# A change to a kernel

A Trainium2 kernel in raw Bass. Each change is traced through the code before it is run; then its result is given, and at the end why.

## The inputs

From the reference program:

~~~python
kernel_name = 'mk_xattn_ffn_d2_seqx_r8_1f18a5'
~~~

The reference program's inputs, by name, type and shape:

~~~text
x: float32 [8, 128, 128]
ctx_768: float32 [8, 128, 96]
L0_xattn_Wq: float32 [128, 128]
L0_xattn_bq: float32 [128]
L0_xattn_Wkv: float32 [256, 96]
L0_xattn_bkv: float32 [256]
L0_xattn_Wo: float32 [128, 128]
L0_xattn_bo: float32 [128]
L0_ffn_router_w: float32 [8, 128]
L0_ffn_expert_fc: float32 [8, 128, 512]
L0_ffn_expert_proj: float32 [8, 128, 512]
L1_xattn_Wq: float32 [128, 128]
L1_xattn_bq: float32 [128]
L1_xattn_Wk: float32 [96, 128]
L1_xattn_bk: float32 [128]
L1_xattn_Wv: float32 [96, 128]
L1_xattn_bv: float32 [128]
L1_xattn_Wo: float32 [128, 128]
L1_xattn_bo: float32 [128]
L1_ffn_Wg: float32 [128, 8]
L1_ffn_bg: float32 [8]
L1_ffn_W1: float32 [8, 128, 256]
L1_ffn_b1: float32 [8, 256]
L1_ffn_W2: float32 [8, 256, 128]
L1_ffn_b2: float32 [8, 128]
~~~

## The kernel

This version passes the check below. Parts that the changes do not touch are left out, as marked.

~~~python
import concourse.bass as bass
from concourse import mybir
from contextlib import ExitStack
import math
B, L, D = 8, 128, 128
M, DC = 128, 96
H, DH = 16, 8
E = 8
F0, F1 = 4 * D, 2 * D
N = B * L
P = 128
C0, C1 = F0 // P, F1 // P
HB = B // 2
HT = (N // 2 + E * (P - 1)) // P
TILES = 2 * HT
XS_PARTS = [(0, 2), (2, 6), (6, HT)]
SCALE = float(DH) ** -0.5
# ... lines 18 to 21 left out
STEPS = 2 * B + LAG + 3
PTR = 8
TRR = 4
FLOOR = 2.0 ** -96
FLOOR_SHIFT = -CLAMP + 96 * math.log(2.0) / SCALE
# ... lines 27 to 33 stand in the diff
    at, out = 0, {}
    for name, n in sizes.items():
        out[name] = (at, at + n)
        at += n
    return out, at
A_AT, A_N = columns(A_COLS)
R_AT, R_N = columns(R_COLS)
def build(nc, x_in, ctx_in, wa_in, wr_in, fc_in, proj_in, w1_in, w2_in, b2_in, out):
# ... lines 42 to 44 left out
    slots_x = [nc.dram_tensor(f"slots_x{h}", (HT * P, D + 1), fp32, kind="Internal").ap() for h in range(2)]
    moe_y = [nc.dram_tensor(f"moe_y{h}", (HB * L + HT * P, D), fp32, kind="Internal").ap() for h in range(2)]
    ctx = ExitStack()
    with ctx:
        def sb(name, shape, dt=fp32):
            return ctx.enter_context(nc.sbuf_tensor(name, shape, dt))
        def sem(name):
            return ctx.enter_context(nc.semaphore(name))
        ident = sb("ident", [P, P])
        ones_bf = sb("ones_bf", [P, P], bf16)
# ... lines 55 to 61 stand in the diff
        full_at = sb("full_at", [P, HB])
        tile_at = sb("tile_at", [P, HT])
        wa = sb("wa", [P, A_N])
        wr = sb("wr", [P, R_N])
        ctxT = sb("ctxT", [DC, B * M])
        fc = sb("fc", [P, E, F0])
        proj = sb("proj", [P, E, C0, D])
        w1 = fc[:].rearrange("p e f -> p (e f)")[:, 0:E * (F1 + C1)].rearrange("p (e f) -> p e f", e=E)
        w2 = proj[:].rearrange("p e c d -> p (e c d)")[:, 0:E * C1 * D].rearrange("p (e c d) -> p e c d", e=E, c=C1)
        b2 = sb("b2", [E, D])
        def wcol(layer, name):
            if layer == 0 and name in A_AT:
                lo, hi = A_AT[name]
                return wa[:, lo:hi]
            lo, hi = R_AT[name + str(layer) if name in ("wo", "bo") else name]
            return wr[:, lo:hi]
        xr = sb("xr", [P, B, D])
        xn = sb("xn", [P, B, D + 1])
        xT = sb("xT", [P, N])
        q4 = sb("q4", [P, 4, N])
        k4 = sb("k4", [P, 4, N])
        vaug = sb("vaug", [P, B, H, 32])
        work = sb("work", [P, 4096])
        work2 = sb("work2", [P, 2048])
        mx = sb("mx", [P, B, H])
        mT = sb("mT", [H, TRR, L])
        PT = sb("PT", [P, PTR, 512])
        osb = sb("osb", [P, 2, 256])
        rc = sb("rc", [P, 2, H])
        att = sb("att", [P, 2, D])
        OT = sb("OT", [P, B, L])
        stats = sb("stats", [P, B, 6])
# ... lines 94 to 103 stand in the diff
        lgm = sb("lgm", [P, B])
        eq = sb("eq", [P, B, E])
        gsb = sb("gsb", [P, B + 1])
        oh = sb("oh", [P, B, E], bf16)
# ... lines 108 to 116 left out
        xs = sb("xs", [P, TILES, D + 1])
        tok_i = sb("tok_i", [P, TILES], i32)
        xsT = sb("xsT", [P, 2, P])
        fcb = work[:, 2048:3072].rearrange("p (t f) -> p t f", t=2)
# ... lines 121 to 126 stand in the diff
        m1 = sb("m1", [P, B])
        m2 = sb("m2", [P, B])
        gsum = sb("gsum", [P, B])
        gates = sb("gates", [P, B, E])
        gT = sb("gT", [E, B, L])
        hT = work2[:].rearrange("p (h c n) -> p h c n", h=2, c=C1)
        ps = ctx.enter_context(nc.psum_tensor("ps", [P, 8, 512], fp32))
        s_x, s_ctx, s_wa, s_wq, s_wr = sem("s_x"), sem("s_ctx"), sem("s_wa"), sem("s_wq"), sem("s_wr")
        s_fc, s_b2, s_zero = sem("s_fc"), sem("s_b2"), sem("s_zero")
        s_w12 = [sem(f"s_w12_{e}") for e in range(E)]
# ... lines 137 to 142 stand in the diff
        k_ps, k_sb, v_ps, v_sb, q_ps, q_sb = (sem(n) for n in ("k_ps", "k_sb", "v_ps", "v_sb", "q_ps", "q_sb"))
        guard_in, guard_cnt, guard_tot, guard_sb, nan_known, ot_guarded = (
            sem(n) for n in ("guard_in", "guard_cnt", "guard_tot", "guard_sb", "nan_known", "ot_guarded"))
        s_ps, s_top, top_clip, m_ps, m_sb = (sem(n) for n in ("s_ps", "s_top", "top_clip", "m_ps", "m_sb"))
        t_row = [sem(f"t_row{i}") for i in range(TRR)]
        st_ps, p_clamp = sem("st_ps"), sem("p_clamp")
        o_ps, o_sb, t_ps, att_sb, a_ps, ot_sb, y_ps = (
            sem(n) for n in ("o_ps", "o_sb", "t_ps", "att_sb", "a_ps", "ot_sb", "y_ps"))
        lg_ps, oh_rdy, cum_ps, slot_rdy, eid_rdy = (
            sem(n) for n in ("lg_ps", "oh_rdy", "cum_ps", "slot_rdy", "eid_rdy"))
        xsT_ps, xsT_sb, fc_rdy, h_ps, h_relu, h_sq, yt_ps, yt_sb = (
            sem(n) for n in ("xsT_ps", "xsT_sb", "fc_rdy", "h_ps", "h_relu", "h_sq", "yt_ps", "yt_sb"))
        lg1_ps, lg1_sub, lg1_exp, gates_rdy, gT_ps, gT_sb, b2_ps, b2_added = (
            sem(n) for n in ("lg1_ps", "lg1_sub", "lg1_exp", "gates_rdy", "gT_ps", "gT_sb", "b2_ps", "b2_added"))
        up_ps, hT_rdy, dn_ps, x_exp = (sem(n) for n in ("up_ps", "hT_rdy", "dn_ps", "x_exp"))
        s_out = sem("s_out")
        xs_in = [[sem(f"xs_in{h}_{i}") for i in range(len(XS_PARTS))] for h in range(2)]
        b_done = sem("b_done")
        y_out = [[sem(f"y_out{h}_{i}") for i in range(YR)] for h in range(2)]
        tok_rdy, tok_base = sem("tok_rdy"), sem("tok_base")
        gathered = [sem(f"gathered{h}") for h in range(2)]
# ... lines 164 to 169 left out
        O_DONE = {2 * b + 7: b for b in range(5)}
        O_DONE.update({16: 5, 18: 6, 20: 7})
        O_T = {2 * b + 8: b for b in range(5)}
        O_T.update({17: 5, 19: 6, 21: 7})
# ... lines 174 to 184 stand in the diff
        GT_BANK = (6, 7)
        UP_BANK = ((3, 4), (5, 0))
        DN_BANK = (1, 2)
        ROUTE = 0
        H_BANK, XT_BANK, Y_BANK = (3, 4), 5, 1
        RING = [{}, {}]
        for layer in range(2):
# ... lines 192 to 199 stand in the diff
                    RING[layer]["st", 2 * m + 1] = len(RING[layer])
                if layer == 0:
                    for i in Q_STEP.get(n, ()):
                        RING[0]["q", i] = len(RING[0])
                if layer == 1 and n == 6:
                    RING[1]["ln"] = len(RING[1])
        ring_at = lambda layer, what: 3 + RING[layer][what] % 3
        ring_no = lambda layer, what: len(RING[0]) * layer + RING[layer][what] + 1
# ... lines 208 to 210 left out
        def _(sp):
            sp.dma_start(ctxT[:], ctx_in).then_inc(s_ctx, 16)
            sp.dma_start(wa[:, 0:A_FIRST], wa_in[:, 0:A_FIRST]).then_inc(s_wa, 16)
            sp.dma_start(wa[:, A_FIRST:A_N], wa_in[:, A_FIRST:A_N]).then_inc(s_wq, 16)
            sp.dma_start(wr[:], wr_in).then_inc(s_wr, 16)
            sp.dma_start(proj[:], proj_in).then_inc(s_fc, 16)
            sp.dma_start(b2[:], b2_in).then_inc(s_b2, 16)
            sp.wait_ge(pool_const, CONSTS)
            sp.wait_ge(tok_base, 1)
            for h in range(2):
                sp.dma_start(slots_x[h].rearrange("(t p) d -> p t d", p=P),
                             xs[:, HT * h:HT * h + HT, :]).then_inc(s_zero, 16)
            sp.dma_start(fc[:], fc_in).then_inc(s_fc, 16)
            def shift_rows(layer):
                for b in range(B):
                    sp.wait_ge(m_sb, BB(layer, b))
# ... lines 227 to 236 stand in the diff
                    sp.dma_start(xs[:, HT * h + lo:HT * h + hi, :],
                                 slots_x[h].rearrange("(t p) d -> p t d", p=P)[:, lo:hi, :]).then_inc(xs_in[h][i], 16)
            def outputs_in(h):
                for i in range(YR):
                    sp.wait_ge(y_out[h][i], 16 * ((HT + YR - 1 - i) // YR))
                sp.dma_start(yg[:, HB * h:HB * h + HB, :],
                             moe_y[h][0:HB * L, :].rearrange("(b p) d -> p b d", p=P)).then_inc(gathered[h], 16)
# ... lines 244 to 249 stand in the diff
            shift_rows(1)
            expert_weights(E - 1)
            for half in range(2):
                sp.wait_ge(x_exp, E * (half + 1))
                sp.dma_start(out.rearrange("(b t) d -> t b d", t=L)[:, 4 * half:4 * half + 4, :],
                             xr[:, 4 * half:4 * half + 4, :]).then_inc(s_out, 16)
            sp.wait_ge(s_out, 32)
        @block.gpsimd
        def _(pool):
# ... lines 259 to 267 left out
            nc.gpsimd.memset(xs[:, :, 0:D], 0.0).then_inc(pool_const, 1)
# ... lines 269 to 274 left out
            nc.gpsimd.iota(xs[:, :, D].rearrange("p (h t) -> p h t", h=2), pattern=[[0, 2], [P, HT]], base=HB * L,
                           channel_multiplier=1, allow_small_or_imprecise_dtypes=True).then_inc(tok_base, 1)
            nc.gpsimd.iota(xn[:, :, D].rearrange("p (h b) -> p h b", h=2), pattern=[[0, 2], [L, HB]], base=0,
                           channel_multiplier=1, allow_small_or_imprecise_dtypes=True)
            link(nc.gpsimd.memset(earlier[:], float(P)))
            nc.gpsimd.affine_select(out=earlier[:], in_=earlier[:], pattern=[[1, E], [-1, E], [0, HB]],
                                    compare_op=ALU.is_gt, fill=0.0, base=0, channel_multiplier=0).then_inc(pool_const, 1)
# ... lines 282 to 287 stand in the diff
                nc.gpsimd.tensor_tensor(rstd[:, sl], ve[:, sl], minus_half[:, sl], ALU.pow).then_inc(ln_rstd, 1)
            def add_bo(layer, half):
                pool.wait_ge(s_wr, 16)
                pool.wait_ge(ln_norm, 4 * layer + half + 1)
                sl = slice(4 * half, 4 * half + 4)
                nc.gpsimd.tensor_tensor(xr[:, sl, :], xr[:, sl, :],
                                        wcol(layer, "bo").unsqueeze(1).to_broadcast([P, 4, D]),
# ... lines 295 to 325 left out
            for j in range(4 * B):
# ... lines 327 to 334 left out
                pool.wait_ge(b_done, ring_no(1, ("st", j)))
# ... lines 336 to 338 left out
        def _(act):
# ... lines 340 to 345 left out
            def ln_evac(k, half):
                act.wait_ge(ln_tr, 2 * k + half + 1)
                if k == 1 and half == 0:
                    act.wait_ge(q_ps, 8)
# ... lines 350 to 356 stand in the diff
                act.wait_ge(ln_tr, 6)
                act.wait_ge(lg_ps, 2)
                nc.scalar.activation(xT[:, 512:1024], ps[:, ring_at(1, "ln"), :], ACT.Copy).then_inc(b_done, 1)
            def keys_evac(layer, i):
# ... lines 361 to 368 stand in the diff
                dst = vaug[:].rearrange("p b (c j g) x -> p (b c) j g x", c=2, j=2)
                for j in range(2):
                    ins = nc.scalar.activation(dst[:, 8 * half:8 * half + 8, j, :, 8 * j:8 * j + 8],
                                               src[:, :, :, 8 * j:8 * j + 8], ACT.Copy)
                ins.then_inc(v_sb, 1)
            def queries_evac(layer, i):
# ... lines 375 to 387 stand in the diff
            def attention(layer):
                def exp(j):
                    act.wait_ge(st_ps, SB(layer, j))
                    if SB(layer, j) > PTR:
                        act.wait_ge(o_ps, SB(layer, j) - PTR)
                    nc.scalar.activation(PT[:, j % PTR, :], ps[:, ring_at(layer, ("st", j)), :], ACT.Exp,
                                         scale=SCALE).then_inc(b_done, 1)
                def top_evac(b):
# ... lines 396 to 398 left out
                    nc.scalar.activation(mT[:, b % TRR, :], ps[0:H, 7, 384:512], ACT.Copy).then_inc(m_sb, 1)
                def o_evac(b):
                    act.wait_ge(o_ps, SB(layer, 4 * b + 3))
                    if layer * B + b >= 2:
                        act.wait_ge(t_ps, layer * B + b - 1)
                    nc.scalar.activation(osb[:, b % 2, :], ps[:, 6, 0:256], ACT.Copy).then_inc(o_sb, 1)
# ... lines 405 to 412 stand in the diff
                        top_evac(n // 2 - 1)
                    if 0 <= m < 2 * B:
                        exp(2 * m + 1)
                    if layer == 0 and n < 2:
                        keys_evac(0, 4 + 2 * n)
                        keys_evac(0, 5 + 2 * n)
                    if layer == 0 and n == 2:
                        ln_evac(0, 1)
                    if layer == 0:
                        for i in Q_STEP.get(n, ()):
                            queries_evac_ring(0, i)
                    if layer == 1 and n == 6:
                        ln_evac_ring()
                    if layer == 1 and n == 11:
                        guard_evac()
                    if n in O_DONE:
                        o_evac(O_DONE[n])
# ... lines 430 to 440 stand in the diff
                        gate_exp(0)
            def gate_exp(half):
                act.wait_ge(lg1_sub, half + 1)
                sl = slice(4 * half, 4 * half + 4)
                nc.scalar.activation(pr[:, sl, :], lg[:, sl, :], ACT.Exp, scale=1.0 / TEMP).then_inc(lg1_exp, 1)
            act.wait_ge(s_wa, 16)
            act.wait_ge(dve_const, 1)
            for i in range(4):
                keys_evac(0, i)
            ln_evac(0, 0)
            for i in range(4):
                queries_evac(0, i)
            attention(0)
            def fc_copy(t):
                expert = act.value_load(eid[0:1, t:t + 1], min_val=0, max_val=E - 1)
                if t >= 2:
# ... lines 457 to 467 stand in the diff
            ln_evac(1, 1)
            for t in range(TILES):
                act.wait_ge(h_ps, t + 1)
                if t >= 2:
                    act.wait_ge(h_sq, t - 1)
                nc.scalar.activation(hr[:, t % 2, :], ps[:, H_BANK[t % 2], :], ACT.Relu).then_inc(h_relu, 1)
                if t + 2 == HT:
                    act.wait_ge(eid_rdy, 2)
                if t + 2 < TILES:
# ... lines 477 to 484 stand in the diff
                nc.scalar.activation(gT[:, 4 * half:4 * half + 4, :].rearrange("p b l -> p (b l)"),
                                     ps[0:E, GT_BANK[half], :], ACT.Copy).then_inc(gT_sb, 1)
            for idx in range(2 * E):
                e = idx % E
                act.wait_ge(s_w12[e], 32)
                for c in range(C1):
# ... lines 491 to 493 left out
                    nc.scalar.activation(hT[:, idx % 2, c, :], ps[:, UP_BANK[idx % 2][c], :], ACT.Gelu,
                                         bias=w1[:, e, F1 + c:F1 + c + 1]).then_inc(hT_rdy, 1)
# ... lines 496 to 504 left out
        def _(dve):
# ... lines 506 to 520 left out
            def ln_normalise(k, half):
# ... lines 522 to 526 left out
                for b in range(4 * half, 4 * half + 4):
                    ins = nc.vector.tensor_scalar(xn[:, b, 0:D], xr[:, b, :], mv[:, b, 0:1], rstd[:, b:b + 1],
                                                  ALU.subtract, ALU.mult)
                ins.then_inc(ln_norm, 1)
            def v_evac(half):
                dve.wait_ge(v_ps, half + 1)
                src = ps[:, V_BANK[0][half], :].rearrange("p (q g x) -> p q g x", g=4, x=16)
                dst = vaug[:].rearrange("p b (c j g) x -> p (b c) j g x", c=2, j=2)
                for j in range(2):
                    ins = nc.vector.tensor_copy(dst[:, 8 * half:8 * half + 8, j, :, 8 * j:8 * j + 8],
                                                src[:, :, :, 8 * j:8 * j + 8])
                ins.then_inc(v_sb, 1)
            def attention(layer):
                def tops(j):
                    dve.wait_ge(s_ps, SB(layer, j))
                    b, g = divmod(j, 4)
# ... lines 543 to 547 left out
                def norm(n, b):
# ... lines 549 to 555 left out
                    nc.vector.tensor_tensor(
                        att[:, b % 2, :].rearrange("p (q j d) -> p q j d", j=2, d=DH),
                        t[:, :, 0:16].rearrange("p q (j d) -> p q j d", d=DH),
                        rc[:, b % 2, :].rearrange("p (q j) -> p q j", j=2).unsqueeze(3).to_broadcast([P, 8, 2, DH]),
                        ALU.mult).then_inc(att_sb, 1)
                def ot(n, b):
# ... lines 562 to 564 left out
                    ins = nc.vector.tensor_scalar(OT[:, b, :], ps[:, 7, 256:384], wcol(layer, "bv"), None, ALU.add)
# ... lines 566 to 578 left out
                for n in range(STEPS):
# ... lines 580 to 593 left out
                    b, odd = divmod(n, 2)
# ... lines 595 to 617 left out
                    gate_probs(0)
                    gate_tops(0)
                    gate_values(0)
                add_and_stats(1)
# ... lines 622 to 628 stand in the diff
                dve.wait_ge(guard_sb, 1)
                nc.vector.tensor_scalar(vmean[:], gsb[:, 0:B], 1.0 / M, wcol(1, "bv"), ALU.mult, ALU.add).then_inc(nan_known, 1)
                nc.vector.tensor_scalar(nan_any[:], gsb[:, B:B + 1], 0.5, None, ALU.is_gt).then_inc(nan_known, 1)
                dve.wait_ge(nan_known, 2)
            def tokens(h):
                for i in range(len(XS_PARTS)):
                    dve.wait_ge(xs_in[h][i], 16)
                nc.vector.tensor_copy(tok_i[:, HT * h:HT * h + HT], xs[:, HT * h:HT * h + HT, D]).then_inc(tok_rdy, 1)
# ... lines 637 to 647 left out
            def gate_logits(half):
                sl = slice(4 * half, 4 * half + 4)
                dve.wait_ge(lg1_ps, half + 1)
                link(nc.vector.tensor_tensor(lg[:, sl, :], ps[:, LG_BANK[half], 0:32].rearrange("p (b e) -> p b e", e=E),
                                             wcol(1, "bg").unsqueeze(1).to_broadcast([P, 4, E]), ALU.add))
                link(nc.vector.tensor_reduce(m1[:, sl], lg[:, sl, :], axis=AX, op=ALU.max))
                nc.vector.tensor_tensor(lg[:, sl, :], lg[:, sl, :], m1[:, sl].unsqueeze(2).to_broadcast([P, 4, E]),
                                        ALU.subtract).then_inc(lg1_sub, 1)
# ... lines 656 to 694 left out
            def place_experts(h):
# ... lines 696 to 699 left out
                nc.vector.tensor_scalar(eid[:, ts], eid_f[:, ts], 1.0, None, ALU.subtract).then_inc(eid_rdy, 1)
# ... lines 701 to 703 left out
            link(nc.vector.memset(vaug[:], 0.0))
            va = vaug[:].rearrange("p b (c j g) x -> p (b c) j g x", c=2, j=2)
            for j in range(2):
                nc.vector.memset(va[:, :, j, :, 16 + j:17 + j], 1.0)
# ... lines 708 to 714 stand in the diff
            dve.wait_ge(s_wa, 16)
            dve.wait_ge(s_ctx, 16)
            ln_normalise(0, 0)
# ... lines 718 to 725 stand in the diff
                if t >= 2:
                    dve.wait_ge(h_ps, t - 1)
                nc.vector.tensor_copy(xsT[:, t % 2, :], ps[:, XT_BANK, 0:P]).then_inc(xsT_sb, 1)
            def y_evac(t):
                dve.wait_ge(yt_ps, t + 1)
                if t >= YR:
                    h, at = divmod(t - YR, HT)
                    dve.wait_ge(y_out[h][at % YR], 16 * (at // YR + 1))
                nc.vector.tensor_copy(ys[:, t % YR, :], ps[:, Y_BANK, 0:D]).then_inc(yt_sb, 1)
# ... lines 735 to 762 left out
            for idx in range(2 * E):
                half, e = divmod(idx, E)
# ... lines 765 to 783 left out
                if idx in (6, 12):
                    dve.wait_ge(b2_ps, idx // 6)
                    dve.wait_ge(x_exp, idx + 1)
                    sl = slice(4 * half, 4 * half + 4)
                    link(nc.vector.tensor_tensor(xr[:, sl, :], ps[:, GT_BANK[half], :].rearrange("p (b d) -> p b d", d=D),
                                                 xr[:, sl, :], ALU.add))
        @block.tensor
# ... lines 791 to 797 stand in the diff
                for i in range(4):
                    b = 4 * half + i
                    ins = mm(ps[:, V_BANK[layer][half], 128 * i:128 * i + 128], ctxT[:, M * b:M * b + M],
                             wcol(layer, "wv")[0:DC, :], start=True, stop=True)
                ins.then_inc(v_ps, 1)
            def ln_transpose(k, half):
                pe.wait_ge(ln_norm, 2 * k + half + 1)
                for i in range(4):
# ... lines 806 to 812 stand in the diff
                   start=True, stop=True).then_inc(q_ps, 1)
            def second_half(layer, n):
                if layer == 0 and n == 0:
                    pe.wait_ge(ln_xT, 1)
                    k_proj(0, 4)
                    pe.wait_ge(q_sb, 1)
                    k_proj(0, 5)
                if layer == 0 and n == 1:
                    pe.wait_ge(q_sb, 2)
                    k_proj(0, 6)
                    pe.wait_ge(q_sb, 4)
                    k_proj(0, 7)
                if layer == 0 and n == 2:
                    pe.wait_ge(k_sb, 5)
                    ln_transpose(0, 1)
                    pe.wait_ge(k_sb, 6)
                    v_proj(0, 0)
                if layer == 0 and n == 3:
                    pe.wait_ge(k_sb, 7)
                    v_proj(0, 1)
                if layer == 0:
                    for i in Q_STEP.get(n, ()):
                        query(0, i)
                if layer == 1 and n == 6:
                    pe.wait_ge(b_done, ring_no(1, "ln") - 3)
                    pe.wait_ge(ln_norm, 6)
                    for i in range(4):
                        ins = nc.tensor.transpose(ps[:, ring_at(1, "ln"), 128 * i:128 * i + 128], xn[:, 4 + i, 0:D], ident[:])
                    ins.then_inc(ln_tr, 1)
            def query(layer, i):
                pe.wait_ge(b_done, ring_no(layer, ("q", i)) - 3)
                mm(ps[:, ring_at(layer, ("q", i)), :], wcol(layer, "wq")[:, P * (i - 4):P * (i - 4) + P], xT[:, 512:1024],
# ... lines 845 to 861 stand in the diff
                        pe.wait_ge(s_top, SB(layer, 2 * n - 2))
                def scores_t(m):
                    b, u = divmod(m, 2)
                    if m == 0 and layer == 0:
                        pe.wait_ge(k_sb, 8)
                        pe.wait_ge(ln_xT, 2)
                        pe.wait_ge(v_sb, 1)
                    if u == 0:
                        pe.wait_ge(t_row[b % TRR], 16 * ((BB(layer, b) - 1) // TRR + 1))
                    if ring_no(layer, ("st", 2 * m + 1)) > 3:
                        pe.wait_ge(b_done, ring_no(layer, ("st", 2 * m + 1)) - 3)
                def score(n, i, k):
                    b, u = divmod(n, 2)
                    r = 32 * (2 * u + i)
                    ins = mm(ps[:, S_BANK(layer, 2 * n + i), P * k:P * k + P], q4[r:r + 32, k, L * b:L * b + L],
                             k4[r:r + 32, k, M * b:M * b + M], start=True, stop=True, tile_position=(r, 0))
                    if k == 3:
                        ins.then_inc(s_ps, 1)
                def score_t(m, i, k):
                    b, u = divmod(m, 2)
                    r = 32 * ((2 * u + i) ^ FLIP)
                    ins = mm(ps[:, ring_at(layer, ("st", 2 * m + i)), P * k:P * k + P], k4[r:r + 32, k, M * b:M * b + M],
                             q4[r:r + 32, k, L * b:L * b + L], start=True, stop=True, tile_position=(r, 0))
                    if k == 3:
                        ins.then_inc(st_ps, 1)
                def top_transpose(b):
                    if layer == 0:
# ... lines 889 to 896 stand in the diff
                        pe.wait_ge(ot_sb, BB(layer, 3))
                    nc.tensor.transpose(ps[0:H, 7, 384:512], mx[:, b, :], ident[:]).then_inc(m_ps, 1)
                def values(j):
                    b, at = divmod(j, 4)
                    g = at ^ FLIP
                    c, first = g // 2, g % 2 == 0
                    if layer == 0:
                        pe.wait_ge(b_done, ring_no(0, ("st", j)))
                    else:
                        pe.wait_ge(p_clamp, j + 1)
                    if at == 0:
                        if b % 4 == 0:
                            pe.wait_ge(v_sb, 2 * layer + 2)
                        if b > 0:
                            pe.wait_ge(o_sb, BB(layer, b - 1))
                    for k in range(4):
                        ins = mm(ps[32 * k:32 * k + 32, 6, 128 * c:128 * c + 128], vaug[:, b, 4 * g + k, :],
# ... lines 914 to 931 left out
                        if b > 0:
                            pe.wait_ge(ot_sb, BB(layer, b - 1))
                    nc.tensor.transpose(ps[:, 7, 256:384], att[:, b % 2, :], ident[:]).then_inc(a_ps, 1)
                def out_proj(half):
# ... lines 936 to 942 stand in the diff
                        pe.wait_ge(ot_guarded, half + 1)
                    for i in range(4):
                        ins = mm(ps[:, y_bank(layer, half), 128 * i:128 * i + 128], OT[:, 4 * half + i, :], wcol(layer, "wo"),
                                 start=True, stop=True)
                    ins.then_inc(y_ps, 1)
                for n in range(STEPS):
# ... lines 949 to 973 left out
                    for u in VALUE_UNITS.get(n, ()):
                        values(2 * u)
                        values(2 * u + 1)
                    if layer == 1 and n == 11:
                        pe.wait_ge(guard_in, 1)
                        pe.wait_ge(guard_cnt, 1)
                        mm(ps[:, 6, 256:256 + B], wcol(1, "wv")[0:DC, :], ctxsum[:], start=True, stop=True)
                        mm(ps[:, 6, 256 + B:256 + B + 1], ones[:], nan_rows[:], start=True, stop=True).then_inc(guard_tot, 1)
                    if n in O_T and not grouped(n):
                        o_transpose(n, O_T[n])
                    if layer == 0 and n == 16:
# ... lines 985 to 1004 stand in the diff
                    if layer == 1 and n == 20:
                        pe.wait_ge(s_top, SB(1, 4 * B - 1))
                        gate_scores(0)
                    if layer == 1 and n == 21:
# ... lines 1009 to 1012 left out
            def gate_scores(half):
                pe.wait_ge(ln_xT, XT_NO(3, half))
                for i in range(4):
                    b = 4 * half + i
                    ins = mm(ps[:, LG_BANK[half], E * i:E * i + E], xT[:, L * b:L * b + L], wcol(1, "wg"), start=True, stop=True)
                ins.then_inc(lg1_ps, 1)
            def expert_up(idx):
                half, e = divmod(idx, E)
                if idx == 0:
                    pe.wait_ge(b_done, ring_no(1, ("st", 4 * B - 1)))
# ... lines 1023 to 1026 left out
                for c in range(C1):
                    mm(ps[:, UP_BANK[idx % 2][c], :], w1[:, e, P * c:P * c + P], xT[:, 512 * half:512 * half + 512],
                       start=True, stop=True).then_inc(up_ps, 1)
            def expert_down(idx):
# ... lines 1031 to 1036 left out
                for i in range(4):
                    for c in range(C1):
                        ins = mm(ps[:, DN_BANK[idx % 2], P * i:P * i + P], hT[:, idx % 2, c, P * i:P * i + P], w2[:, e, c, :],
# ... lines 1040 to 1046 left out
            def gated_b2(half):
                pe.wait_ge(gT_sb, half + 1)
                pe.wait_ge(s_b2, 16)
                for i in range(4):
                    ins = mm(ps[:, GT_BANK[half], D * i:D * i + D], gT[:, 4 * half + i, :], b2[:], start=True, stop=True)
                ins.then_inc(b2_ps, 1)
            def router(h):
                pe.wait_ge(ln_xT, 3 + h)
                if h == 0:
                    pe.wait_ge(k_sb, 9)
                if h == 1:
                    pe.wait_ge(eid_rdy, 1)
                for i in range(HB):
                    b = HB * h + i
                    ins = mm(ps[:, ROUTE, E * i:E * i + E], xT[:, L * b:L * b + L], wcol(0, "rw"), start=True, stop=True)
                ins.then_inc(lg_ps, 1)
            def ranks(h):
                pe.wait_ge(oh_rdy, h + 1)
                mine = oh[:, HB * h:HB * h + HB, :]
                mm(ps[:, ROUTE, 64:96], before[:], mine.rearrange("p b e -> p (b e)"), start=True, stop=False)
                for b in range(HB - 1):
                    mm(ps[:, ROUTE, 64 + E * (b + 1):96].rearrange("p (b e) -> p b e", e=E), ones_bf[:],
                       mine[:, b:b + 1, :].to_broadcast([P, HB - 1 - b, E]), start=False, stop=(b == HB - 2))
                for b in range(HB):
                    ins = mm(ps[:, ROUTE, 96:104], ones_bf[:], mine[:, b, :], start=(b == 0), stop=(b == HB - 1))
# ... lines 1072 to 1074 left out
            for i in range(4):
                k_proj(0, i)
            pe.wait_ge(pool_const, CONSTS)
            ln_transpose(0, 0)
            pe.wait_ge(s_wq, 16)
            for i in range(3):
                q_proj(0, i)
            pe.wait_ge(k_sb, 4)
# ... lines 1083 to 1094 stand in the diff
                        pe.wait_ge(xs_in[t // HT][i], 16)
                if t >= 1:
                    pe.wait_ge(xsT_sb, t)
                nc.tensor.transpose(ps[:, XT_BANK, 0:P], xs[:, t, 0:D], ident[:]).then_inc(xsT_ps, 1)
            def up(t):
# ... lines 1100 to 1103 left out
                for c in range(C0):
                    ins = mm(ps[:, H_BANK[t % 2], P * c:P * c + P], fcb[:, t % 2, P * c:P * c + P], xsT[:, t % 2, :],
                             start=True, stop=True)
                ins.then_inc(h_ps, 1)
            def down(t):
# ... lines 1109 to 1112 left out
                for c in range(C0):
                    ins = mm(ps[:, Y_BANK, 0:D], h2[:, t % 2, P * c:P * c + P],
# ... lines 1115 to 1119 left out
            for t in range(TILES):
# ... lines 1121 to 1126 left out
                    pe.wait_ge(eid_rdy, 2)
                if t >= 1:
                    down(t - 1)
                if t == 1:
# ... lines 1131 to 1138 stand in the diff
            for idx in range(2 * E):
                expert_down(idx)
                if idx + 2 < 2 * E:
                    expert_up(idx + 2)
# ... lines 1143 to 1155 left out
def kernel(**inputs):
# ... lines 1157 to 1159 left out
    def get(name):
        return np.asarray(inputs[name])
    def rows(a):
        out = np.zeros((P, a.shape[1]), a.dtype)
        out[:a.shape[0]] = a
        return out
    def spaced(a):
# ... lines 1167 to 1172 stand in the diff
        return out.reshape(P, 4)
    def spread(a):
        return np.broadcast_to(a[None, :], (P, a.shape[0]))
    vperm = np.array([DH * (4 * k + 2 * c + j) + d for c in range(2) for k in range(4) for j in range(2) for d in range(DH)])
    kv = get("L0_xattn_Wkv").reshape(H, 2, DH, DC)
    bkv = get("L0_xattn_bkv").reshape(H, 2, DH)
    layer0 = dict(
        wk=spaced(rows(kv[:, 0].reshape(D, DC).T)), wv=rows(kv[:, 1].reshape(D, DC)[vperm].T),
        wq=spaced(get("L0_xattn_Wq").T), bq=bias4(get("L0_xattn_bq")),
# ... lines 1182 to 1190 stand in the diff
        ctxT=get("ctx_768").reshape(B * M, DC).T,
        wa=np.concatenate([layer0[n] for n in A_COLS], axis=1),
        wr=np.concatenate([rest[n] for n in R_COLS], axis=1),
        fc=get("L0_ffn_expert_fc").transpose(1, 0, 2),
        proj=get("L0_ffn_expert_proj").reshape(E, D, C0, P).transpose(3, 0, 2, 1),
        w1=np.concatenate([get("L1_ffn_W1"), get("L1_ffn_b1").reshape(E, C1, P).transpose(0, 2, 1)], axis=2).transpose(1, 0, 2),
        w2=get("L1_ffn_W2").reshape(E, C1, P, D).transpose(2, 0, 1, 3),
        b2=get("L1_ffn_b2"))
    nc = bacc.Bacc("TRN2", target_bir_lowering=False, num_devices=1)
    in_map, args = {}, []
    for name, a in arrays.items():
        in_map["in_" + name] = np.ascontiguousarray(a)
        args.append(nc.dram_tensor("in_" + name, in_map["in_" + name].shape, mybir.dt.from_np(in_map["in_" + name].dtype), kind="ExternalInput").ap())
    out = nc.dram_tensor("out", (N, D), mybir.dt.float32, kind="ExternalOutput").ap()
    build(nc, *args, out)
    result = run_bass_kernel_spmd(nc, [in_map], core_ids=[0])
    return result.results[0]["out"].reshape(_OUT)
~~~

## The check

Each version is built for the chip and then run in the instruction-level simulator with its race detector on. The run must end, and the outputs must be finite and agree with the reference within bounds. A version can fail by a data race, a semaphore race, a deadlock, NaN or inf, wrong values, a read of memory that it has not written, or a refusal by the build. The simulator fills memory that was never written with NaN and refuses most reads of bytes that still belong to an earlier tile.

## Change 1, to the kernel above

~~~diff
--- before.py
+++ after.py
@@ -27,7 +27,7 @@
 GATE_EPS = 1e-9
 LN_EPS = 1e-5
 A_COLS = dict(wk=512, wv=128, bk=4, bv=1, bq=4, wq=512)
-R_COLS = dict(wo0=128, bo0=128, rw=8, wk=512, wv=128, wq=512, bq=4, bk=4, bv=1, wo1=128, bo1=128,
+R_COLS = dict(wo0=128, bo0=128, rw=8, wk=128, wv=128, wq=128, bq=1, bk=1, bv=1, wo1=128, bo1=128,
               wg=8, bg=8)
 A_FIRST = 512 + 128 + 4 + 1
 def columns(sizes):
@@ -55,7 +55,8 @@
         ones = sb("ones", [P, P])
         before = sb("before", [P, P], bf16)
         shift_row = sb("shift_row", [P, 1])
-        bk4 = sb("bk4", [P, 2, 4])
+        bk4 = sb("bk4", [P, 4])
+        zero_rows = sb("zero_rows", [H, N])
         minus_half = sb("minus_half", [P, B])
         rank_down = sb("rank_down", [P, E])
         earlier = sb("earlier", [P, E, E, HB])
@@ -94,10 +95,10 @@
         mv = sb("mv", [P, B, 2])
         ve = sb("ve", [P, B])
         rstd = sb("rstd", [P, B])
-        qk_sums = sb("qk_sums", [P, 16])
+        qk_sums = sb("qk_sums", [P, 4])
         ctxsum = sb("ctxsum", [DC, B])
         vmean = sb("vmean", [P, B])
-        tn2 = sb("tn2", [P, 16])
+        tn2 = sb("tn2", [P, 4])
         nan_rows = sb("nan_rows", [P, 1])
         nan_any = sb("nan_any", [P, 1], i32)
         lg = sb("lg", [P, B, E])
@@ -121,6 +122,7 @@
         hr = work[:, 3072:4096].rearrange("p (t f) -> p t f", t=2)
         h2 = work2[:, 0:1024].rearrange("p (t f) -> p t f", t=2)
         ys = sb("ys", [P, YR, D])
+        dense = work[:, 0:2048].rearrange("p (i n) -> p i n", i=4)
         yg = work2[:, 1024:2048].rearrange("p (b d) -> p b d", d=D)
         pr = sb("pr", [P, B, E])
         p2 = sb("p2", [P, B, E])
@@ -137,6 +139,9 @@
         scattered = [sem(f"scattered{h}") for h in range(2)]
         pool_const = sem("pool_const")
         dve_const = sem("dve_const")
+        zero_rdy, q_zeroed = sem("zero_rdy"), sem("q_zeroed")
+        k_in = [sem(f"k_in{h}") for h in range(2)]
+        q_in = [sem(f"q_in{h}") for h in range(2)]
         dve_chain, act_chain, pool_chain = sem("dve_chain"), sem("act_chain"), sem("pool_chain")
         ln_var, ln_rstd, ln_norm, ln_tr, ln_xT = (sem(n) for n in ("ln_var", "ln_rstd", "ln_norm", "ln_tr", "ln_xT"))
         bo_added = sem("bo_added")
@@ -174,11 +179,10 @@
         A_T = {10: 0, 12: 1, 14: 2, 15: 3, 17: 4, 18: 5, 20: 6, 22: 7}
         grouped = lambda n: n % 2 == 0 and n <= 2 * B
         Q_STEP = {4: (4,), 5: (5,), 6: (6, 7)}
-        QS = lambda layer, i: 4 * layer + i
         FLIP = 2 * (1 - LAG % 2)
-        K_BANK = [[0, 1, 2, 3, 4, 5, 6, 3], [0, 2, 1, 2, 3, 4, 5, 0]]
+        K_BANK = [[0, 1, 2, 3, 4, 5, 6, 3], [0, 1]]
         S_BANK = lambda layer, j: j if layer == 1 and j < 6 else j % 3
-        Q_BANK = [[5, 6, 7, 3], [2, 6, 7, 0]]
+        Q_BANK = [[5, 6, 7, 3], [2]]
         V_BANK = [[5, 6], [7, 6]]
         LN_BANK = [[4, 4], [1, 2], [0, None], [0, 6]]
         LG_BANK = (1, 7)
@@ -192,8 +196,7 @@
             for n in range(STEPS):
                 m = n - LAG
                 if layer == 1 and n == 7:
-                    for i in range(4, 8):
-                        RING[1]["q", i] = len(RING[1])
+                    RING[1]["q", 1] = len(RING[1])
                 if 0 <= m < 2 * B:
                     RING[layer]["st", 2 * m] = len(RING[layer])
                 if 0 <= m < 2 * B:
@@ -227,10 +230,31 @@
                     sp.dma_start(q4[DH:P:32, :, L * b:L * b + L], mT[:, b % TRR, :]).then_inc(t_row[b % TRR], 16)
                     if layer == 1 and b >= 1:
                         expert_weights(b - 1)
+                    if layer == 1 and b == 2:
+                        queries_in(1)
             def expert_weights(e):
                 sp.dma_start(w1[:, e, :], w1_in[:, e, :]).then_inc(s_w12[e], 16)
                 sp.dma_start(w2[:, e], w2_in[:, e]).then_inc(s_w12[e], 16)
+            def keys_in(h):
+                sp.wait_ge(k_sb, 8 + h + 1)
+                if h == 1:
+                    sp.wait_ge(st_ps, 4 * B)
+                spread(k4, h, h, k_in[h])
+            def queries_in(h):
+                if h == 0:
+                    sp.wait_ge(q_sb, 5)
+                else:
+                    sp.wait_ge(b_done, ring_no(1, ("q", 1)))
+                spread(q4, 2 + h, h, q_in[h])
+            def spread(dst, i, h, landed):
+                for g in range(4):
+                    sp.dma_start(dst[32 * g:32 * g + DH, :, 512 * h:512 * h + 512],
+                                 dense[32 * g:32 * g + 32, i, :]).then_inc(landed, 16)
             shift_rows(0)
+            keys_in(0)
+            keys_in(1)
+            sp.wait_ge(zero_rdy, 1)
+            sp.dma_start(q4[DH:P:32, :, 0:N], zero_rows[:]).then_inc(q_zeroed, 16)
             def slots_in(h):
                 sp.wait_ge(scattered[h], 16 * HB)
                 for i, (lo, hi) in enumerate(XS_PARTS):
@@ -244,6 +268,7 @@
             slots_in(0)
             slots_in(1)
             outputs_in(0)
+            queries_in(0)
             outputs_in(1)
             sp.wait_ge(fc_rdy, TILES)
             sp.wait_ge(yt_ps, TILES)
@@ -282,6 +307,7 @@
             link(nc.gpsimd.memset(ones_bf[:], 1.0))
             link(nc.gpsimd.affine_select(out=before[:], in_=ones_bf[:], pattern=[[1, P]], compare_op=ALU.is_gt,
                                          fill=0.0, base=0, channel_multiplier=-1))
+            nc.gpsimd.memset(zero_rows[:], 0.0).then_inc(zero_rdy, 1)
             def rsqrt(k, half):
                 pool.wait_ge(ln_var, 2 * k + half + 1)
                 sl = slice(4 * half, 4 * half + 4)
@@ -350,7 +376,7 @@
                 if k == 2:
                     act.wait_ge(lg_ps, half + 1)
                 if k == 3 and half == 0:
-                    act.wait_ge(q_ps, 16)
+                    act.wait_ge(q_ps, 10)
                 nc.scalar.activation(xT[:, 512 * half:512 * half + 512], ps[:, LN_BANK[k][half], :],
                                      ACT.Copy).then_inc(ln_xT, 1)
             def ln_evac_ring():
@@ -361,8 +387,11 @@
                 act.wait_ge(k_ps, 8 * layer + i + 1)
                 half, k = divmod(i, 4)
                 nc.scalar.activation(k4[:, k, 512 * half:512 * half + 512], ps[:, K_BANK[layer][i], :], ACT.Identity,
-                                     bias=bk4[:, layer, k:k + 1],
-                                     accum_out=qk_sums[:, i:i + 1] if layer else None).then_inc(k_sb, 1)
+                                     bias=bk4[:, k:k + 1]).then_inc(k_sb, 1)
+            def dense_keys_evac(half):
+                act.wait_ge(k_ps, 8 + half + 1)
+                nc.scalar.activation(dense[:, half, :], ps[:, K_BANK[1][half], :], ACT.Identity, bias=wcol(1, "bk"),
+                                     accum_out=qk_sums[:, half:half + 1]).then_inc(k_sb, 1)
             def values_evac(half):
                 act.wait_ge(v_ps, 2 + half + 1)
                 src = ps[:, V_BANK[1][half], :].rearrange("p (q g x) -> p q g x", g=4, x=16)
@@ -375,13 +404,19 @@
                 act.wait_ge(q_ps, 8 * layer + i + 1)
                 half, k = divmod(i, 4)
                 nc.scalar.activation(q4[:, k, 512 * half:512 * half + 512], ps[:, Q_BANK[layer][i], :], ACT.Identity,
-                                     bias=wcol(layer, "bq")[:, k:k + 1],
-                                     accum_out=qk_sums[:, 8 + i:9 + i] if layer else None).then_inc(q_sb, 1)
+                                     bias=wcol(layer, "bq")[:, k:k + 1]).then_inc(q_sb, 1)
+            def dense_queries_evac():
+                act.wait_ge(q_ps, 9)
+                nc.scalar.activation(dense[:, 2, :], ps[:, Q_BANK[1][0], :], ACT.Identity, bias=wcol(1, "bq"),
+                                     accum_out=qk_sums[:, 2:3]).then_inc(q_sb, 1)
             def queries_evac_ring(layer, i):
                 act.wait_ge(q_ps, 8 * layer + i + 1)
                 nc.scalar.activation(q4[:, i % 4, 512:1024], ps[:, ring_at(layer, ("q", i)), :], ACT.Identity,
-                                     bias=wcol(layer, "bq")[:, i % 4:i % 4 + 1],
-                                     accum_out=qk_sums[:, 8 + i:9 + i] if layer else None).then_inc(b_done, 1)
+                                     bias=wcol(layer, "bq")[:, i % 4:i % 4 + 1]).then_inc(b_done, 1)
+            def dense_queries_evac_ring():
+                act.wait_ge(q_ps, 10)
+                nc.scalar.activation(dense[:, 3, :], ps[:, ring_at(1, ("q", 1)), :], ACT.Identity, bias=wcol(1, "bq"),
+                                     accum_out=qk_sums[:, 3:4]).then_inc(b_done, 1)
             def guard_evac():
                 act.wait_ge(guard_tot, 1)
                 nc.scalar.activation(gsb[:], ps[:, 6, 256:256 + B + 1], ACT.Copy).then_inc(guard_sb, 1)
@@ -405,8 +440,7 @@
                 for n in range(STEPS):
                     m = n - LAG
                     if layer == 1 and n == 7:
-                        for i in range(4, 8):
-                            queries_evac_ring(1, i)
+                        dense_queries_evac_ring()
                     if 0 <= m < 2 * B:
                         exp(2 * m)
                     if n % 2 == 0 and 2 <= n <= 2 * B:
@@ -430,11 +464,9 @@
                     if layer == 0 and n == 17:
                         ln_evac(1, 0)
                     if layer == 0 and n == 16:
-                        keys_evac(1, 0)
-                    if layer == 0 and 18 <= n <= 20:
-                        keys_evac(1, n - 17)
-                    if layer == 0 and 20 < n:
-                        keys_evac(1, n - 17)
+                        dense_keys_evac(0)
+                    if layer == 0 and n == 19:
+                        dense_keys_evac(1)
                     if layer == 1 and n == 19:
                         ln_evac(3, 0)
                     if layer == 1 and n == 21:
@@ -457,11 +489,9 @@
                     act.wait_ge(h_ps, t - 1)
                 nc.scalar.activation(fcb[:, t % 2, :], fc[:, bass.ds(expert, 1), :].rearrange("p a f -> p (a f)"),
                                      ACT.Copy).then_inc(fc_rdy, 1)
-            keys_evac(1, 6)
             act.wait_ge(eid_rdy, 1)
             act.wait_ge(s_fc, 32)
             fc_copy(0)
-            keys_evac(1, 7)
             fc_copy(1)
             values_evac(0)
             values_evac(1)
@@ -477,8 +507,8 @@
                     fc_copy(t + 2)
                 if t == 17:
                     ln_evac(2, 0)
-                if t >= 18:
-                    queries_evac(1, t - 18)
+                if t == 18:
+                    dense_queries_evac()
             attention(1)
             def gates_evac(half):
                 act.wait_ge(gT_ps, half + 1)
@@ -622,7 +652,7 @@
                 if layer == 0:
                     ln_normalise(1, 1)
             def guard_count():
-                dve.wait_ge(b_done, ring_no(1, ("q", 7)))
+                dve.wait_ge(b_done, ring_no(1, ("q", 1)))
                 link(nc.vector.tensor_tensor(tn2[:], qk_sums[:], qk_sums[:], ALU.not_equal))
                 nc.vector.tensor_reduce(nan_rows[:], tn2[:], axis=AX, op=ALU.add).then_inc(guard_cnt, 1)
             def guard_means():
@@ -708,7 +738,7 @@
             dve.wait_ge(pool_const, 1)
             link(nc.vector.tensor_reduce(shift_row[:], ident[:, DH:P:32], axis=AX, op=ALU.add))
             dve.wait_ge(s_wa, 16)
-            nc.vector.tensor_scalar(bk4[:, 0, :], wcol(0, "bk"), shift_row[:, 0:1], None, ALU.subtract).then_inc(dve_const, 1)
+            nc.vector.tensor_scalar(bk4[:], wcol(0, "bk"), shift_row[:, 0:1], None, ALU.subtract).then_inc(dve_const, 1)
             dve.wait_ge(s_x, 16)
             ln_stats(0, 0)
             ln_stats(0, 1)
@@ -718,8 +748,6 @@
             ln_normalise(0, 1)
             nc.vector.tensor_reduce(ctxsum[:], ctxT[:].rearrange("p (b m) -> p b m", m=M), axis=AX,
                                     op=ALU.add).then_inc(guard_in, 1)
-            dve.wait_ge(s_wr, 16)
-            nc.vector.tensor_scalar(bk4[:, 1, :], wcol(1, "bk"), shift_row[:, 0:1], None, ALU.subtract).then_inc(dve_const, 1)
             attention(0)
             def xsT_evac(t):
                 dve.wait_ge(xsT_ps, t + 1)
@@ -791,7 +819,7 @@
         def _(pe):
             mm = nc.tensor.matmul
             def k_proj(layer, i):
-                half, k = divmod(i, 4)
+                half, k = divmod(i, 4) if layer == 0 else (i, 0)
                 mm(ps[:, K_BANK[layer][i], :], wcol(layer, "wk")[0:DC, P * k:P * k + P],
                    ctxT[:, 512 * half:512 * half + 512], start=True, stop=True).then_inc(k_ps, 1)
             def v_proj(layer, half):
@@ -806,7 +834,7 @@
                     ins = nc.tensor.transpose(ps[:, LN_BANK[k][half], 128 * i:128 * i + 128], xn[:, 4 * half + i, 0:D], ident[:])
                 ins.then_inc(ln_tr, 1)
             def q_proj(layer, i):
-                half, k = divmod(i, 4)
+                half, k = divmod(i, 4) if layer == 0 else (i, 0)
                 if k == 0:
                     pe.wait_ge(ln_xT, 4 * layer + half + 1)
                 mm(ps[:, Q_BANK[layer][i], :], wcol(layer, "wq")[:, P * k:P * k + P], xT[:, 512 * half:512 * half + 512],
@@ -845,17 +873,22 @@
                    start=True, stop=True).then_inc(q_ps, 1)
             def second_queries():
                 pe.wait_ge(b_done, ring_no(1, "ln"))
-                for i in range(4, 8):
-                    query(1, i)
+                pe.wait_ge(b_done, ring_no(1, ("q", 1)) - 3)
+                mm(ps[:, ring_at(1, ("q", 1)), :], wcol(1, "wq"), xT[:, 512:1024], start=True, stop=True).then_inc(q_ps, 1)
             def attention(layer):
                 def scores(n):
                     b, u = divmod(n, 2)
                     if u == 0 and b % 4 == 0:
-                        pe.wait_ge(k_sb, 8 * layer + b + 4)
-                        if b == 4:
-                            pe.wait_ge(b_done, ring_no(layer, ("q", 7)))
+                        if layer == 1:
+                            pe.wait_ge(k_in[b // 4], 64)
+                            pe.wait_ge(q_zeroed, 16)
+                            pe.wait_ge(q_in[b // 4], 64)
+                        elif b == 4:
+                            pe.wait_ge(k_sb, 8)
+                            pe.wait_ge(b_done, ring_no(0, ("q", 7)))
                         else:
-                            pe.wait_ge(q_sb, QS(layer, 4))
+                            pe.wait_ge(k_sb, 4)
+                            pe.wait_ge(q_sb, 4)
                     if layer == 1 and n == 3:
                         pe.wait_ge(s_top, SB(layer, 1))
                     elif n >= (4 if layer else 1):
@@ -889,8 +922,10 @@
                         pe.wait_ge(s_top, SB(layer, 4 * b + 3))
                     else:
                         pe.wait_ge(top_clip, b + 1)
-                    if b == 0:
-                        pe.wait_ge(q_sb, QS(layer, 3))
+                    if b == 0 and layer == 0:
+                        pe.wait_ge(q_sb, 3)
+                    elif b == 0:
+                        pe.wait_ge(v_sb, 3)
                     else:
                         pe.wait_ge(m_sb, BB(layer, b - 1))
                     if b == B - 1:
@@ -936,7 +971,7 @@
                     pe.wait_ge(s_wr, 16)
                     pe.wait_ge(s_top, SB(layer, 4 * B - 3 + half))
                     if layer == 0 and half == 1:
-                        pe.wait_ge(k_sb, 11)
+                        pe.wait_ge(k_sb, 10)
                     if layer == 0:
                         pe.wait_ge(ot_sb, BB(0, 4 * half + 3))
                     else:
@@ -985,20 +1020,10 @@
                         pe.wait_ge(s_top, SB(0, 4 * B - 1))
                         k_proj(1, 0)
                     if layer == 0 and n == 17:
-                        k_proj(1, 1)
                         ln_transpose(1, 0)
                     if layer == 0 and n == 18:
-                        k_proj(1, 2)
+                        k_proj(1, 1)
                         ranks(0)
-                    if layer == 0 and n == 19:
-                        pe.wait_ge(k_sb, 10)
-                        k_proj(1, 3)
-                    if layer == 0 and n == 20:
-                        k_proj(1, 4)
-                    if layer == 0 and n == 21:
-                        k_proj(1, 5)
-                    if layer == 0 and n == 22:
-                        k_proj(1, 6)
                     if layer == 1 and n == 18:
                         pe.wait_ge(s_top, SB(1, 4 * B - 2))
                         ln_transpose(3, 0)
@@ -1083,12 +1108,9 @@
             q_proj(0, 3)
             attention(0)
             pe.wait_ge(slot_rdy, 1)
-            k_proj(1, 7)
             v_proj(1, 0)
             v_proj(1, 1)
-            pe.wait_ge(k_sb, 12)
             ln_transpose(1, 1)
-            pe.wait_ge(k_sb, 16)
             def xs_transpose(t):
                 for i, (lo, _) in enumerate(XS_PARTS):
                     if t % HT == lo:
@@ -1131,8 +1153,8 @@
                     ranks(1)
                 if t == 17:
                     ln_transpose(2, 0)
-                if t >= 18:
-                    q_proj(1, t - 18)
+                if t == 18:
+                    q_proj(1, 0)
             down(TILES - 1)
             pe.wait_ge(yt_sb, TILES)
             attention(1)
@@ -1167,6 +1189,8 @@
         out = np.zeros((a.shape[0], 4, 4, 32), a.dtype)
         out[..., 0:DH] = a.reshape(a.shape[0], 4, 4, DH)
         return out.reshape(a.shape[0], 512)
+    def groups(a):
+        return a.reshape(a.shape[0], 4, 4, DH).transpose(0, 2, 3, 1).reshape(a.shape[0], D)
     def bias4(a):
         out = np.zeros((4, 32, 4), a.dtype)
         out[:, 0:DH, :] = a.reshape(4, 4, DH).transpose(1, 2, 0)
@@ -1182,9 +1206,9 @@
         bk=bias4(bkv[:, 0].reshape(D)), bv=bkv[:, 1].reshape(D)[vperm][:, None])
     rest = dict(
         wo0=get("L0_xattn_Wo").T[vperm], bo0=spread(get("L0_xattn_bo")), rw=get("L0_ffn_router_w").T,
-        wk=spaced(rows(get("L1_xattn_Wk"))), wv=rows(get("L1_xattn_Wv")[:, vperm]), wq=spaced(get("L1_xattn_Wq")),
-        bq=bias4(get("L1_xattn_bq")),
-        bk=bias4(get("L1_xattn_bk")), bv=get("L1_xattn_bv")[vperm][:, None],
+        wk=groups(rows(get("L1_xattn_Wk"))), wv=rows(get("L1_xattn_Wv")[:, vperm]), wq=groups(get("L1_xattn_Wq")),
+        bq=groups(get("L1_xattn_bq")[None]).T,
+        bk=groups(get("L1_xattn_bk")[None]).T, bv=get("L1_xattn_bv")[vperm][:, None],
         wo1=get("L1_xattn_Wo")[vperm], bo1=spread(get("L1_xattn_bo")), wg=get("L1_ffn_Wg"), bg=spread(get("L1_ffn_bg")))
     arrays = dict(
         x=get("x").reshape(N, D),
~~~

### Trace

1. Hunks in diff order.
 - R_COLS: layer-1 wk and wq shrink to 128 columns, bq and bk to 1.
 - `bk4` becomes [P, 4]; `zero_rows` [16, 1024] is new.
 - `qk_sums` and `tn2` become 4 wide.
 - `dense` is a view of `work[:, 0:2048]`.
 - New semaphores: `zero_rdy`, `q_zeroed`, `k_in`, `q_in`.
 - `QS` goes; `K_BANK[1]` = [0, 1]; `Q_BANK[1]` = [2].
 - RING[1] takes one "q" entry instead of four.
 - SP gains `keys_in`, `queries_in`, `spread` and the zero DMA. Pool gains a memset.
 - ACT gets dense evacuations. DVE loses its `s_wr` wait and its second bk4 write.
 - PE: projections, waits in `scores`, `top_transpose` and `out_proj`, and removed `k_sb` 10, 12 and 16 waits.
 - Host gains `groups`.

2. Does the layout agree? `spaced` puts channel (k, g, d) at column 128k+32g+d. `groups` transposes to (g, d, k), so the dense row is 32g+4d+k. `spread` reads partitions 32g..32g+31 and writes `dst[32g:32g+8, :, 512]`, ordered d, k, n. Source row 4d+k pairs with destination (d, k). Both sides hold 32·512 elements. The unequal ranks match the form of the working `q4[DH:P:32, :, ...]` from `mT` copy, where each side keeps partitions in dim 0. Values agree.

3. Are the unspread rows right? Layer-0 keys use bias `bk4`, which subtracts `shift_row`. Row 32g+8 of k4 is therefore -1 and rows 9..31 are zero, since padded weights are zero. `spread` touches rows 0..7 only, so the -1 survives. Row 8 of q4 holds layer-0 shifts and must be zero for layer-1 `score`: the `zero_rows` DMA does that, with 4·4·1024 elements on both sides. The Pool memset writes the source and `zero_rdy` orders it.

4. Can `keys_in(0)` overwrite k4 while layer 0 reads it? It waits `k_sb` 9 only. Layer 0 gives 8, and `dense_keys_evac(0)` gives 9 at ACT n=16. ACT has by then run `exp` through m=16-LAG. LAG is not printed. The old code's `k_proj(1, 4)` used bank 3 at n=20 and its step numbers reach 22; LAG 4 fits, giving m=12, batch 6. Every st_ps for batches 0..3 has been waited on ACT, and columns 0:512 belong to those batches. The old `keys_evac(1, 0)` wrote the same columns at that point. `keys_in(1)` adds `st_ps` 32, which covers every layer-0 `score_t`; the zero DMA follows it on SP, so q4 row 8 is also free.

5. Do layer-1 `scores` wait for everything? b=0: `k_in[0]` 64, `q_zeroed` 16, `q_in[0]` 64. b=4: `k_in[1]` and `q_in[1]` 64. Each 64 is four DMAs of 16, and the full total is awaited. The Trainium skill (DMA) says only the full count means all data landed; these waits are for full counts. Later shift DMAs follow m_sb, which follows scores, so zero and shift writes to row 8 are ordered.

6. Counts. q_sb: four layer-0 evacuations, then `dense_queries_evac` makes 5, as `queries_in(0)` asks. q_ps: 8, then 9 at t=18, then 10 in the ring; `ln_evac(3, 0)` asks 10. `q_proj(1, 0)` waits ln_xT 5, given at t=17. k_sb ends at 10.

7. Ring, with LAG 4 as in step 4: st at 0..5 through n=6, ln=6, q=7, then st 8, 9. PE waits ring_no-3 before q. ACT runs ln at n=6, the dense query first at n=7, then the two exps: same order as the numbering. Entry 9 waits for entry 6, so bank reuse holds.

8. Banks. `k_proj(1, 1)` writes bank 1 at n=18, after `ln_transpose(1, 0)` used bank 1. The old `k_proj(1, 2)` sat in the same place and bank; `router(0)`, which waits ln_xT 3, must precede `ranks(0)`, though its call line is left out. `out_proj(1)` now waits k_sb 10, the bank-1 evacuation that k_sb 11 was. `ln_transpose(1, 1)` uses bank 2 and lost k_sb 12, but no layer-1 key is in bank 2 now; s_top 32 and ln_norm cover older readers. Losing k_sb 16 frees banks 3, 4, 5 and 0 of key users; `values` has waited on the last exps, and `router(0)` waits k_sb 9 for bank 0. `top_transpose(0)` in layer 1 shares bank 7 with `v_proj(1, 0)`; v_sb 3 is `values_evac(0)`.

9. Is anything lost with DVE's `s_wr` wait? wr is read by `k_proj(1, 0)` at n=16 and by ACT's `wcol(1, "bk")`. `out_proj` holds `pe.wait_ge(s_wr, 16)`. `out_proj(0)` must precede `ln_transpose(1, 0)` at n=17, because that needs ln_norm 3. Its call is left out; its s_top wait of j=29 is weaker than j=31 in front of `k_proj(1, 0)`, which fits a place just before it. ACT follows through k_ps. `dve_const` now reaches 1; the printed wait asks 1.

10. Can SP deadlock? `shift_rows(1)`, b=2, follows m_sb from ACT n=6, then waits for the ring query at ACT n=7, which needs PE n=7. PE stops for `q_in[1]` only at n=8. `queries_in(0)` needs ACT t=18, which does not need `outputs_in(1)`. `keys_in` precedes `slots_in(0)`; its k_sb 10 and st_ps 32 come from layer-0 steps, before PE's first xs_in wait. No cycle.

11. Does anyone else use `work[:, 0:2048]` while dense lives? Printed views take 2048:4096 (`fcb`, `hr`). Other users would be in left-out lines. Slices 0..3 have separate columns, so dense never overwrites itself.

12. Guard: four accumulators, the last before the b_done that `guard_count` waits on; `nan_any` only tests above 0.5. Space: wr loses about 3.0 KiB and zero_rows adds 4 KiB, a small growth.

13. Weighing: the riskiest new access is the half-0 key spread into k4 during layer 0, closed by `sp.wait_ge(k_sb, 8 + h + 1)` behind ACT's exps. Residual risk lies in the unprinted place of `out_proj(0)` and unprinted uses of `work`. No printed line fails, so a pass is forecast.

Verdict before the run: it passes the check (chance of passing: 80 in 100).

### Result

The version passed the check.

## Why change 1 passed

A near version was refused by the build:

~~~text
AssertionError: Cannot rearrange SBTensorHandle or PSumTensorHandle across different partitions
  line 213, in build: @block.sync
  line 253, in _: keys_in(0)
  line 242, in keys_in: spread(k4, h, h).then_inc(k_in[h], 16)
  line 250, in spread: return sp.dma_start(dst[:].rearrange("(g r) a n -> g r a n", r=32)[:, 0:DH, :, 512 * h:512 * h + 512],
~~~

From that version to this one:

~~~diff
--- before.py
+++ after.py
@@ -240,5 +240,5 @@
                 if h == 1:
                     sp.wait_ge(st_ps, 4 * B)
-                spread(k4, h, h).then_inc(k_in[h], 16)
+                spread(k4, h, h, k_in[h])
             def queries_in(h):
                 if h == 0:
@@ -246,8 +246,9 @@
                 else:
                     sp.wait_ge(b_done, ring_no(1, ("q", 1)))
-                spread(q4, 2 + h, h).then_inc(q_in[h], 16)
-            def spread(dst, i, h):
-                return sp.dma_start(dst[:].rearrange("(g r) a n -> g r a n", r=32)[:, 0:DH, :, 512 * h:512 * h + 512],
-                                    dense[:, i, :])
+                spread(q4, 2 + h, h, q_in[h])
+            def spread(dst, i, h, landed):
+                for g in range(4):
+                    sp.dma_start(dst[32 * g:32 * g + DH, :, 512 * h:512 * h + 512],
+                                 dense[32 * g:32 * g + 32, i, :]).then_inc(landed, 16)
             shift_rows(0)
             keys_in(0)
@@ -880,7 +881,7 @@
                     if u == 0 and b % 4 == 0:
                         if layer == 1:
-                            pe.wait_ge(k_in[b // 4], 16)
+                            pe.wait_ge(k_in[b // 4], 64)
                             pe.wait_ge(q_zeroed, 16)
-                            pe.wait_ge(q_in[b // 4], 16)
+                            pe.wait_ge(q_in[b // 4], 64)
                         elif b == 4:
                             pe.wait_ge(k_sb, 8)
~~~

The delicate place is the regrouping from dense rows to spaced rows. Layer 1 now projects into `dense`, where group g occupies partitions 32g to 32g+31 in the order 4d+k, and `spread` must land them on partitions 32g to 32g+7 of `k4` or `q4`, with k along the free dimension. The loop `for g in range(4):` does it with one DMA per group. Each side is then a plain slice whose partitions stay in dim 0: 8·4·512 elements on the destination, 32·512 on the source.

The near version tried all groups in one DMA through `dst[:].rearrange("(g r) a n -> g r a n", r=32)`. That splits the partition dimension in two, and the builder refused it: "Cannot rearrange SBTensorHandle or PSumTensorHandle across different partitions". The rule is in the message; the Trainium skill's SBUF and DMA pages give the ground, since the partition comes from dim 0 alone and a later step of whole rows stays inside the partition.

Four DMAs now add 4·16 = 64 to `k_in[h]` or `q_in[h]`, and `pe.wait_ge(k_in[b // 4], 64)` and its `q_in` twin ask for all of it. With 16, parts of several DMAs could meet the wait.

On a chip. No chip run of this version is shown, and a pass in the simulator leaves that open.

The trace in hindsight. Step 2 decided it: dim 0 stays the partition on both sides. Step 5 counted 64 rightly.

Step 7, "ACT runs ln at n=6, the dense query first at n=7", holds on the printed lines.

Step 8 is only loosely worded: the shorter `K_BANK[1]`, not the lost k_sb 16 wait, leaves banks 3, 4 and 5 without layer-1 keys, and `router(0)` does wait k_sb 9 for the key left in bank 0.

LAG 4 in steps 4 and 7, the place of `out_proj(0)` in step 9 and the users of `work` in step 11 rested on left-out lines; the pass shows that no fault arose there in the simulator, but it does not print LAG.

To carry over. When a DMA must scatter rows over strided partition groups of an SBUF tensor, check that no rearrange splits the partition dimension, and that the waits count every DMA of the resulting loop.
